# A change to a kernel

A Trainium2 kernel in raw Bass. Each change is traced through the code before it is run; then its result is given, and at the end why.

## The inputs

From the reference program:

~~~python
kernel_name = 'mk_conv_attn_hybrid_d2_conv_nhwc256_r2_b9772a'
~~~

The reference program's inputs, by name, type and shape:

~~~text
x: float32 [8, 32, 32, 128]
L0_conv_dw1: float32 [128]
L0_conv_pw1: float32 [128, 128]
L0_conv_b1: float32 [128]
L0_conv_dw2: float32 [128]
L0_conv_pw2: float32 [128, 128]
L0_conv_b2: float32 [128]
L0_conv_gamma: float32 [1]
L1_attn_W_in: float32 [584, 128]
L1_attn_conv_w: float32 [320, 4]
L1_attn_conv_b: float32 [320]
L1_attn_dt_bias: float32 [8]
L1_attn_A_log: float32 [8]
L1_attn_Dp: float32 [8]
L1_attn_gnorm_w: float32 [256]
L1_attn_norm_w: float32 [128]
L1_attn_W_out: float32 [128, 256]
L1_ffn_router_w: float32 [8, 128]
L1_ffn_w1: float32 [8, 341, 128]
L1_ffn_w2: float32 [8, 128, 341]
L1_ffn_w3: float32 [8, 341, 128]
~~~

## The kernel

This version passes the check below. Parts that the changes do not touch are left out, as marked.

~~~python
import concourse.bass as bass
from concourse import mybir
from contextlib import ExitStack
def conv_attn_ssm_moe(nc, x, xT, dw1, pw1, b1, dw2, pw2, b2, gamma, w_zdt, w_xbc, conv_w, conv_b,
                      dt_bias, a_log, d_skip, gnorm_w, norm_w, w_outT, routerT, w1T, w3T, w2T, out):
    fp32, bf16, f32r = mybir.dt.float32, mybir.dt.bfloat16, mybir.dt.float32r
    ALU, ACT, AX = mybir.AluOpType, mybir.ActivationFunctionType, mybir.AxisListType
    P = 128
    TILES = x.shape[0] // P
    NT = 8
    SEQ = NT * P
    C = x.shape[1]
    H, HD, NS = 8, 32, 32
    DI = H * HD
    TAPS = 4
    LAG = 5
    ATANH = [1.0, 0.33333157962211934, 0.20012429465084794, 0.1398064909942622, 0.14087686162896493]
    E, TOP = 8, 2
    HID = w1T.shape[2]
    HC = [(P * k, min(P, HID - P * k)) for k in range(-(-HID // P))]
# ... lines 21 to 26 stand in the diff
    PAD = TOP * TOKENS
    LN_EPS, RMS_EPS, FLT_EPS = 1e-5, 1e-5, 1.1920928955078125e-07
    ctx = ExitStack()
    with ctx:
        def sb(name, shape, dt=fp32):
            return ctx.enter_context(nc.sbuf_tensor(name, shape, dt))
# ... lines 33 to 38 left out
        tri = sb("tri", [P, P])
        ones = sb("ones", [P, P])
# ... lines 41 to 52 left out
        XT, X = sb("XT", [P, SEQ]), sb("X", [P, NT, C])
        QH, QL = sb("QH", [P, SEQ], f32r), sb("QL", [P, SEQ], f32r)
        V = sb("V", [P, NT, C])
# ... lines 56 to 66 left out
        SX = sb("SX", [P, 2, 3, 2 * P])
# ... lines 68 to 85 left out
        SQ, SS = sb("SQ", [P, DI]), sb("SS", [P, 1])
        RY = sb("RY", [P, 2, 2])
        YT = sb("YT", [P, 2, P])
        T2 = sb("T2", [P, TILES, C])
        BN2, MV2 = sb("BN2", [P, NT, 6]), sb("MV2", [P, NT, 2])
        rs2 = sb("rs2", [P, 3, NT])
        XA = sb("XA", [P, TOP, NT, ROW])
        VT = sb("VT", [P, 4 * P])
        rT = sb("rT", [P, 64])
        LG, PB, OHS, SA, PM = (sb(n, [P, NT, E]) for n in ("LG", "PB", "OHS", "SA", "PM"))
# ... lines 96 to 99 left out
        r8 = sb("r8", [P, 6, NT])
        PCT = sb("PCT", [P, 2, NT, E])
        OFF = sb("OFF", [P, NT + 1, E])
        iota8, ebase = sb("iota8", [P, E]), sb("ebase", [P, E])
        TOK = sb("TOK", [P, NT])
        SLF = sb("SLF", [P, TOP, NT])
        SL = sb("SL", [P, TOP, NT], mybir.dt.uint32)
        ZT = sb("ZT", [P, 2 * E, ROW])
        ZI = sb("ZI", [P, E], mybir.dt.uint32)
        pidx = sb("pidx", [P, 1])
# ... lines 110 to 116 stand in the diff
        TBI = sb("TBI", [P, 2, SLOTS + 1], mybir.dt.int32)
        W1, W3 = sb("W1", [P, E * HID]), sb("W3", [P, E * HID])
        W2 = sb("W2", [P, E, len(HC), C])
        GX = sb("GX", [P, GROUP, ROW])
# ... lines 121 to 123 left out
        HT = V[:].rearrange("p t c -> p (t c)")[:, 0:2 * len(HC) * P].rearrange("p (a k t) -> p a k t", a=2, t=P)
        YE = sb("YE", [P, GROUP, C])
        DIX = sb("DIX", [P, GROUP, 1], mybir.dt.uint32)
        GATE = sb("GATE", [P, GROUP, 1])
        xg = nc.dram_tensor("rows_by_expert", [E * REGION + E * P, ROW], fp32, kind="Internal").ap()
        yg = nc.dram_tensor("results_by_choice", [PAD + 2 * E * P, C], fp32, kind="Internal").ap()
        pX, pY = ps("pX", [P, 2 * 512]), ps("pY", [P, 2 * 512])
        pa, pb, pc, pd = (ps(n, [P, 512]) for n in ("pa", "pb", "pc", "pd"))
        S = {}
# ... lines 133 to 136 left out
        def s(name):
            if name not in S:
                S[name] = sem(name)
            return S[name]
        def upto(eng, name, base, c):
            if not isinstance(base, int):
                eng.wait_ge(s(name), base + c)
            elif base + c > 0:
                eng.wait_ge(s(name), min(base + c, TILES))
        def apart(eng):
            eng.sem_inc(s("apart"), 1)
        class Steps:
            def __init__(self, eng, name, base, c, tiles, per_tile):
                self.eng, self.sem, self.n = eng, s(name), 0
                self.start, self.total = base * per_tile + c * per_tile, tiles * per_tile
            def then(self, ins, last=False):
                self.n += 1
                assert self.n < self.total
                if last:
                    ins.then_inc(self.sem, self.total - self.n + 1)
                    self.n = self.total
                else:
                    ins.then_inc(self.sem, 1)
                self.eng.wait_ge(self.sem, self.start + self.n)
        def there(base, c):
            return not isinstance(base, int) or 0 <= base + c < TILES
        block = ctx.enter_context(nc.Block())
        def batches(eng, step):
            for i in range(2 * NT):
                step(i // NT * NT, i % NT)
# ... lines 167 to 173 stand in the diff
        def _(sp):
            def load(dst, src):
                sp.dma_start(dst, src).then_inc(s("loaded"), 16)
            row = lambda v, n: v.rearrange("(a n) -> a n", a=1).broadcast_to([P, n])
            sp.dma_start(XT[:], xT[0:P, :]).then_inc(s("xT_loaded"), 16)
            xtok = x.rearrange("(t p) c -> p t c", p=P)
            for h in range(2):
                half = slice(h * NT // 2, (h + 1) * NT // 2)
                sp.dma_start(X[:, half, :], xtok[:, half, :]).then_inc(s(f"x{h}_loaded"), 16)
# ... lines 183 to 188 left out
            sp.wait_ge(s("zeroed"), 1)
            load(cw[:, 0:2, :], conv_w[0:2 * P, :].rearrange("(m p) k -> p m k", p=P))
            load(cw[0:2 * NS, 2, :], conv_w[2 * P:, :])
            for m in range(3):
                part = conv_b[m * P:min((m + 1) * P, DI + 2 * NS)]
# ... lines 194 to 200 left out
            def load_expert(dst, src):
                sp.dma_start(dst, src).then_inc(s("experts_loaded"), 16)
# ... lines 203 to 206 left out
            def step(base):
                upto(sp, "t_ready", base, NT // 2)
                sp.dma_start(X[:, 0:NT // 2, :], xtok[:, bass.ds(base + NT, NT // 2), :]).then_inc(s("x0_loaded"), 16)
                upto(sp, "projected", base, NT)
                sp.dma_start(XT[:], xT[bass.ds(base * 16 + P, P), :]).then_inc(s("xT_loaded"), 16)
                upto(sp, "t_ready", base, NT)
                sp.dma_start(X[:, NT // 2:, :], xtok[:, bass.ds(base + NT + NT // 2, NT // 2), :]).then_inc(s("x1_loaded"), 16)
            step(0)
            with sp.Fori(NT, TILES - 2 * NT + 1, NT) as base:
# ... lines 216 to 228 stand in the diff
                    sp.wait_ge(s("gxt_ps"), t + j + 1 - GROUP)
                    sp.wait_ge(s("dix_ready"), t + j + 1 - GROUP)
# ... lines 231 to 237 stand in the diff
                sp.wait_ge(s(f"ye{j}_scattered"), 16 // GROUP * SLOTS)
            def y_load(b):
                for c_ in range(TOP):
                    src = yg[bass.ds(b * NT * P + c_ * TOKENS, NT * P), :].rearrange("(t p) c -> p t c", p=P)
                    sp.dma_start(Y01[b % len(Y01)][c_], src).then_inc(s(f"y{b % len(Y01)}_loaded"), 16)
            for b in range(TILES // NT):
                if b >= len(Y01):
                    sp.wait_ge(s("added"), b + 1 - len(Y01))
                y_load(b)
        @block.tensor
        def _(pe):
            mm = nc.tensor.matmul
# ... lines 250 to 257 left out
            def rows_of_x(base, grp):
                upto(pe, "xa_ready", base, 4 * grp - 4)
                upto(pe, "st_ready", base, 2)
                upto(pe, "yo_ready", base, 2)
                if grp:
                    upto(pe, "lg_ready", base, -4)
                for j in range(4):
                    last = nc.tensor.transpose(pd[:, P * j:P * j + P], XA[:, 0, 4 * grp + j, 0:C], ident[:])
                last.then_inc(s("vT_ps"), 4)
            def logits(base, grp):
                upto(pe, "vT_ready", base, 4 * grp - 4)
# ... lines 269 to 274 stand in the diff
                front_a, front_b = i % 2 == 1 and there(base, fa), i % 2 == 0 and there(base, fb)
                decays = i % 2 == 1 and there(base, k)
                par, half = (k // 2) % 2, k % 2
                tk = slice(P * half, P * half + P)
# ... lines 279 to 298 left out
                if front_b:
                    upto(pe, "xnT_ready", base, fb + 2)
                    upto(pe, "t2_ready", base, e)
                    mm(pb[:, 0:DI + H], XNT[:, 0:P], wz[:], start=True, stop=True).then_inc(s("z_ps"), 1)
                    upto(pe, "st_ready", base, k)
                    upto(pe, "yo_ready", base, k)
                    mm(pd[:, 0:DI + H], XNT[:, P:2 * P], wz[:], start=True, stop=True).then_inc(s("z_ps"), 1)
# ... lines 306 to 392 left out
                if front_a:
# ... lines 394 to 399 left out
                    mm(pY[:, 0:256], wx[:, 2 * P:3 * P], XNT[:], start=True, stop=True).then_inc(s("xbc2_ps"), 2)
                if there(base, k):
# ... lines 402 to 407 left out
                    if i == 7 and there(base, -NT):
                        upto(pe, "lg_ready", base, 0)
                    if k % NT != 0:
                        mm(pd[:, 0:DI], CTP[:, par, tk], ST[:], start=True, stop=True)
                    last = mm(pd[:, DI:2 * DI], BNAT[:], XW[:], start=k % NT == 0, stop=True, skip_group_check=True)
                    last.then_inc(s("state_ps"), 1)
# ... lines 414 to 422 stand in the diff
                    mm(pc[:, 0:64], tri[:], AD[:], start=True, stop=True, skip_group_check=True)
                    mm(pc[:, 64:128], ones[:], AD[:], start=True, stop=True, skip_group_check=True).then_inc(s("cum_ps"), 2)
            pe.wait_ge(s("q_setup"), 1)
            pe.wait_ge(s("xT_loaded"), 16)
            project_q()
# ... lines 428 to 434 stand in the diff
                nc.tensor.transpose(pa[:, 0:P], GX[:, j, 0:C], ident[:]).then_inc(s("gxt_ps"), 1)
            def experts_of(t):
                packed = pe.value_load(TBI[0:1, 1, bass.ds(t, 1)], min_val=0, max_val=E ** DIGITS - 1)
                return [packed // E ** j % E for j in range(DIGITS)]
            def hidden(n, par, expert, between):
                pe.wait_ge(s("gxt_ready"), n)
                cols = bass.ds(expert * HID, HID)
                mm(pX[:, 512 * par:512 * par + HID], GXT[:, par, :], W1[:, cols], start=True, stop=True).then_inc(s("h1_ps"), 1)
                between()
                mm(pY[:, 512 * par:512 * par + HID], GXT[:, par, :], W3[:, cols], start=True, stop=True).then_inc(s("h3_ps"), 1)
            def hidden_T(n, par):
                pe.wait_ge(s("hh_ready"), n)
                if not (isinstance(n, int) and n == 1):
                    pe.wait_ge(s("hT_ready"), n - 1)
                for k, (h0, hn) in enumerate(HC):
                    last = nc.tensor.transpose(pc[0:hn, P * k:P * k + P], HH[:, par, h0:h0 + hn], ident[:])
# ... lines 451 to 460 stand in the diff
                for j in range(GROUP):
                    def between():
                        if not (isinstance(t, int) and t + j == SLOTS - 1):
                            x_T(t, j + 1)
                        if not (isinstance(t, int) and t + j == 0):
                            hidden_T(t + j, (j - 1) % 2)
# ... lines 467 to 475 stand in the diff
            result(SLOTS - 1, 0, experts[0])
            hidden_T(SLOTS, 1)
            result(SLOTS, 1, experts[1])
        @block.scalar
        def _(act):
            A = nc.scalar.activation
# ... lines 482 to 489 left out
            def step(base, i):
# ... lines 491 to 495 left out
                if decays:
                    upto(act, "cum1", base, k + 2)
                    A(ECUM[:, kpar], CT[:, 0:16].rearrange("p (a b) -> p a b", a=2), ACT.Exp)
                    A(ETOT[:, kpar], CT[:, 64:80].rearrange("p (a b) -> p a b", a=2), ACT.Exp).then_inc(s("ecum_ready"), 2)
                    upto(act, "sx_ready", base, k + 2)
                    A(CTP[0:NS, kpar, :], SX[NS:2 * NS, kpar, 2, :], ACT.Copy).then_inc(s("bc_ready"), 2)
                    upto(act, "dec_in", base, k + 2)
                    A(DEC[:, kpar], R1b[:], ACT.Exp).then_inc(s("dec_exp"), 2)
                if there(base, o):
                    upto(act, "pT_ps", base, o + 1)
                    upto(act, "o_ps", base, o)
                    A(PT[:], pY[:], ACT.Copy).then_inc(s("pt_act"), 1)
                if decays:
                    upto(act, "ct3_ps", base, k + 2)
                    A(CT3[0:48, kpar, :], pb[:, :].bitcast(bf16)[0:48, 0:P], ACT.Copy)
                    A(NCT3[0:48, kpar, :], pb[:, :].bitcast(bf16)[0:48, 0:P], ACT.Copy, scale=-1.0).then_inc(s("ct3_ready"), 2)
# ... lines 512 to 532 left out
                if there(base, i):
# ... lines 534 to 536 left out
                    A(PR[:], pX[:], ACT.Exp, bias=NM[:, i:i + 1], accum_out=RS[:, i:i + 1]).then_inc(s("exp_ready"), 1)
                if there(base, e):
                    upto(act, "yg_ready", base, e + 1)
                    upto(act, "sst_ready", base, e)
                    A(SQ[:], YG[:], ACT.Square, accum_out=SS[:]).then_inc(s("ss_ready"), 1)
                    upto(act, "yT_ps", base, e + 1)
                    A(YT[:].rearrange("p a b -> p (a b)"), pb[:, 0:DI], ACT.Copy).then_inc(s("yT_ready"), 1)
                if front_a:
                    upto(act, "xnT_ps", base, fa + 2)
                    A(XNT[:], pc[:, 0:2 * P], ACT.Copy).then_inc(s("xnT_ready"), 2)
                if there(base, k):
                    upto(act, "d_ps", base, k + 1)
                    A(ED[:].rearrange("p h t -> p (h t)"), pY[:], ACT.Exp).then_inc(s("expD_ready"), 1)
# ... lines 550 to 553 left out
                if i == 7 and there(base, -NT):
                    rows_of_x(base, 1)
                    upto(act, "xa_ready", base, 0)
                    A(XA[:, 1, :, 0:C], XA[:, 0, :, 0:C], ACT.Copy).then_inc(s("xa_copied"), NT)
# ... lines 558 to 561 left out
                if front_a:
                    fo = (fa % NT) * P + TAPS - 1
                    upto(act, "xbc01_ps", base, fa + 2)
                    A(XBC[:, 0:2, fo:fo + 256], pc[:].rearrange("p (m t) -> p m t", m=2), ACT.Copy).then_inc(s("xbc01_evac"), 2)
                    upto(act, "xbc2_ps", base, fa + 2)
                    A(XBC[:, 2, fo:fo + 256], pY[:, 0:256], ACT.Copy).then_inc(s("xbc2_evac"), 2)
                    upto(act, "xbc2_evac", base, fa + 2)
                    upto(act, "sx_ready", base, fa)
                    for m in range(3):
                        last = A(CV[:, m, :], XBC[:, m, fo:fo + 256], ACT.Identity, bias=cb[:, m:m + 1], scale=cw[:, m, 3:4])
                        if m == 1:
                            last.then_inc(s("cv01_evac"), 2)
                    last.then_inc(s("cv_evac"), 2)
                if i == 6 and there(base, -NT):
# ... lines 576 to 585 stand in the diff
                    A(V[:].rearrange("p j c -> p (j c)"), pX[:], ACT.Copy).then_inc(s("v_copied"), NT)
                if front_b:
                    upto(act, "conv_ready", base, fb + 2)
                    upto(act, "sx_ready", base, fb)
# ... lines 590 to 595 stand in the diff
                A(VT[:], pd[:], ACT.Copy).then_inc(s("vT_ready"), 4)
            act.wait_ge(s("qps"), NT)
            take_q()
            act.wait_ge(s("loaded"), 16 * NLOAD)
            A(hrow[:, 1, :], hrow[:, 1, :], ACT.Exp).then_inc(s("a_exp"), 1)
            batches(act, step)
            def rows_T(n, par):
                act.wait_ge(s("gxt_ps"), n)
                A(GXT[:, par, :], pa[:, 0:P], ACT.Copy).then_inc(s("gxt_ready"), 1)
            def silu(n, par):
                act.wait_ge(s("h1_ps"), n)
                A(SH[:, par, :], pX[:, 512 * par:512 * par + HID], ACT.Silu).then_inc(s("silu_ready"), 1)
            def gate(t, j):
                n = t + j + 1
                act.wait_ge(s("y_ps"), n)
# ... lines 611 to 617 stand in the diff
                        rows_T(t + j + 2, (j + 1) % 2)
                    silu(t + j + 1, j % 2)
                    if j >= 2:
# ... lines 621 to 630 stand in the diff
                gate(SLOTS - GROUP, GROUP - j)
            for b in range(TILES // NT):
                tiles = slice(b * NT, b * NT + NT)
                act.wait_ge(s("added"), b + 1)
                act.dma_start(out.rearrange("(t p) c -> p t c", p=P)[:, tiles, :], T2[:, tiles, :]).then_inc(s("stored"), 16)
            act.wait_ge(s("stored"), 16 * (TILES // NT))
        @block.gpsimd
        def _(pool):
# ... lines 639 to 660 left out
            g.memset(EXPERT[:], 0.0).then_inc(s("iotas"), 1)
            g.memset(ZT[:], 0.0).then_inc(s("zt_ready"), 1)
# ... lines 663 to 667 left out
            g.iota(TB[:, 0, 0:2 * E], [[P, 2 * E]], base=PAD, channel_multiplier=1, **lazy).then_inc(s("iotas"), 1)
            pool.wait_ge(s("iotas"), 2)
            pool.wait_ge(s("zt_ready"), 1)
            g.tensor_copy(ZT[:, :, C + 1], TB[:, 0, 0:2 * E]).then_inc(s("zt_ready"), 1)
            g.tensor_scalar(ebase[:], iota8[:], float(REGION), -1.0, ALU.mult, ALU.add).then_inc(s("iotas"), 1)
            def norm_for_experts(base):
                upto(pool, "mv2_ready", base, 0)
                steps = Steps(pool, "norm2_steps", base, -NT, NT, 1)
# ... lines 676 to 680 left out
                g.tensor_scalar(rs2[:, 2, :], rs2[:, 0, :], -1.0, 1.0, ALU.mult, ALU.mult).then_inc(s("rstd2_ready"), NT)
            def step(base, i):
                o, k, e = i - 1, i - LAG, i - LAG - 1
                fn = i - 2
                par, half = (k // 2) % 2, k % 2
                if there(base, k):
                    b3 = lambda t: t[:, par, half, :, None].broadcast_to([P, H, HD])
                    v3 = lambda t: t[:, 0:DI].rearrange("p (h d) -> p h d", h=H)
                    if k % NT != 0:
                        upto(pool, "st_ready", base, k)
                        upto(pool, "ecum_ready", base, k + 1)
                        g.tensor_tensor(v3(STE)[0:NS], v3(ST)[0:NS], ETOT[0:NS, par, half, :, None].broadcast_to([NS, H, HD]), ALU.mult).then_inc(s("ste_ready"), 1)
# ... lines 693 to 705 left out
                if there(base, e):
# ... lines 707 to 709 left out
                    g.tensor_scalar(RY[:, 0, 0:1], SS[:], 1.0 / DI, RMS_EPS, ALU.mult, ALU.add).then_inc(s("sst_ready"), 1)
# ... lines 711 to 715 left out
                if 3 <= i <= 5 and there(base, -2 * NT):
                    if i == 3:
                        upto(pool, "slots_ready", base, -NT)
                        upto(pool, "xb_ready", base, -NT)
# ... lines 720 to 726 stand in the diff
                    mean, var = MV[:, fn % NT:fn % NT + 2, 0], MV[:, fn % NT:fn % NT + 2, 1]
                    upto(pool, "mv_ready", base, fn + 2)
                    steps = Steps(pool, "norm_steps", base, fn, 2, 2)
                    upto(pool, "tr_ready", base, fn)
                    apart(pool)
# ... lines 732 to 734 left out
                    steps.then(g.tensor_tensor(st[:, 4, 0:4], st[:, 0, 0:4], mhalf[:, 0:1].broadcast_to([P, 4]), ALU.pow), True)
                    apart(pool)
                    g.tensor_scalar(st[:, 6, 0:2], st[:, 4, 0:2], 1.0, 1.0, ALU.mult, ALU.add)
                    g.tensor_tensor(st[:, 5, 0:4].rearrange("p (a b) -> p a b", a=2), st[:, 4, 0:4].rearrange("p (a b) -> p a b", a=2),
                                    st[:, 2, None, 0:2].broadcast_to([P, 2, 2]), ALU.mult).then_inc(s("norm_ready"), 2)
# ... lines 740 to 754 stand in the diff
        def _(dve):
            v = nc.vector
            tt, ts, stt = v.tensor_tensor, v.tensor_scalar, v.scalar_tensor_tensor
# ... lines 758 to 762 left out
            def route_a(base):
                bc = lambda a: a[:, :, None].broadcast_to([P, NT, E])
                steps = Steps(dve, "route_a_steps", base, -2 * NT, NT, 4)
                then = steps.then
                v.tensor_copy(XA[:, 0, :, C + 1], TOK[:])
                ts(XA[:, 1, :, C + 1], TOK[:], float(TOKENS), None, ALU.add)
                upto(dve, "pexp_ready", base, -NT)
                then(v.tensor_reduce(r8[:, 1, :], PB[:], AX.X, ALU.add))
# ... lines 771 to 801 stand in the diff
                for c_ in range(TOP):
# ... lines 803 to 808 stand in the diff
                front_a, front_b = i % 2 == 1 and there(base, fa), i % 2 == 0 and there(base, fb)
                decays = i % 2 == 1 and there(base, k)
                par, half = (k // 2) % 2, k % 2
                fpar = (fb // 2) % 2
                b3 = lambda t: t[:, par, half, :, None].broadcast_to([P, H, HD])
# ... lines 814 to 819 left out
                if decays:
                    upto(dve, "th_ready", base, k + 2)
                    stt(SX[:, par].rearrange("p a b -> p (a b)"), TH[:].rearrange("p a b -> p (a b)"), 1.0, CV[:].rearrange("p a b -> p (a b)"), ALU.add, ALU.mult).then_inc(s("sx_ready"), 2)
# ... lines 823 to 825 left out
                    tt(R1b[:], p3(64), CUM, ALU.subtract).then_inc(s("dec_in"), 2)
                    upto(dve, "cum2", base, k + 2)
                    tt(R1[:], CUM, C3[:, 0], ALU.subtract).then_inc(s("cum3"), 2)
# ... lines 829 to 831 left out
                    tt(C3[:, 2], R1[:], C3[:, 1], ALU.subtract).then_inc(s("c3_ready"), 2)
# ... lines 833 to 839 left out
                if there(base, i):
                    upto(dve, "s_ready", base, i + 1)
                    v.tensor_reduce(NM[:, i:i + 1], pX[:], AX.X, ALU.max, negate=True).then_inc(s("nm_ready"), 1)
                if front_b:
                    for j in range(2):
                        bank = (pb, pd)[j]
                        upto(dve, "tz_ready", base, fb + j + 1)
                        stt(SZ[:, fpar, j, :], TZ[:, j, :], 1.0, bank[:, 0:DI], ALU.add, ALU.mult).then_inc(s("sz_ready"), 1)
                        tt(dts[:, 0, j, :], bank[:, DI:DI + H], hrow[:, 0, :], ALU.add).then_inc(s("u_ready"), 1)
                    upto(dve, "u_ready", base, fb + 2)
                    stt(dts[:, 1], dts[:, 0], -1.0, dts[:, 0], ALU.mult, ALU.min).then_inc(s("nau_ready"), 2)
                    ts(dts[:, 3], dts[:, 0], 0.0, None, ALU.max)
                    upto(dve, "conv_tap2", base, fb + 2)
                    steps = Steps(dve, "softplus_steps", base, fb, 2, 8)
                    upto(dve, "enau_ready", base, fb + 2)
                    ts(dts[:, 4], dts[:, 2], 2.0, None, ALU.add).then_inc(s("e2_ready"), 2)
# ... lines 856 to 869 left out
                if there(base, k):
# ... lines 871 to 873 left out
                    tt(v3(XDT[:, k % 2, :]), v3(pa), b3(DT), ALU.mult).then_inc(s("xdt_ready"), 1)
                if front_b:
                    steps.then(tt(dts[:, 6], dts[:, 5], dts[:, 5], ALU.mult))
# ... lines 877 to 885 stand in the diff
                    steps.then(stt(dts[:, 8], dts[:, 7], ATANH[3], dts[:, 6], ALU.add, ALU.mult))
                    conv(1, 1)
                    steps.then(stt(dts[:, 7], dts[:, 8], ATANH[2], dts[:, 6], ALU.add, ALU.mult))
                    conv(1, 2).then_inc(s("conv_tap1"), 2)
                    steps.then(stt(dts[:, 8], dts[:, 7], ATANH[1], dts[:, 6], ALU.add, ALU.mult))
# ... lines 891 to 895 left out
                if there(base, o):
                    upto(dve, "rcp_ready", base, o + 1)
                    ts(RG[:, o % NT:o % NT + 1], RG[:, o % NT:o % NT + 1], pcol[:, 4:5], None, ALU.mult).then_inc(s("rg_ready"), 1)
                if front_b:
                    upto(dve, "cum_ps", base, fb)
                    stt(AD[:, 0:16].rearrange("p (a b) -> p a b", a=2), DT[:, fpar], -1.0, hrow[:, 1:2, :].broadcast_to([P, 2, H]), ALU.mult, ALU.mult).then_inc(s("ad_ready"), 2)
                if there(base, k):
# ... lines 903 to 905 left out
                    tt(M[:], ED[:], GT[:, None, :].broadcast_to([P, H, P]), ALU.mult).then_inc(s("m_ready"), 1)
                if there(base, o):
# ... lines 908 to 914 left out
                    stt(TA[:, o % NT, :], pa[:, 0:C], RG[:, o % NT:o % NT + 1], X[:, o % NT, :], ALU.mult, ALU.add).then_inc(s("t_ready"), 1)
                if there(base, e):
# ... lines 917 to 920 left out
                    stt(t2, pb[:, 0:C], RY[:, 1, 0:1], TR[:, e % NT, :], ALU.mult, ALU.add).then_inc(s("t2_ready"), 1)
# ... lines 922 to 942 left out
                if front_b:
                    upto(dve, "cum_ps", base, fb + 2)
                    upto(dve, "dec_exp", base, fb)
                    v.tensor_copy(CT[:], pc[:, 0:P]).then_inc(s("cum1"), 2)
                if i == 2 and there(base, -2 * NT):
                    upto(dve, "places_ps", base, -NT)
                    v.tensor_copy(PCT[:].rearrange("p m a b -> p (m a b)"), pc[:, P:2 * P]).then_inc(s("places_read"), NT)
                if there(base, k) and k % NT != 0:
                    upto(dve, "state_ps", base, k + 1)
                    upto(dve, "y2_ready", base, k)
                    tt(v3(YO), v3(pd), b3(ECUM), ALU.mult).then_inc(s("yo_ready"), 1)
# ... lines 954 to 959 left out
                if there(base, k):
                    if k % NT != 0:
                        upto(dve, "ste_ready", base, k + 1)
                        tt(ST[0:NS, :], STE[0:NS, :], pd[0:NS, DI:2 * DI], ALU.add).then_inc(s("st_ready"), 1)
                    else:
                        upto(dve, "state_ps", base, k + 1)
# ... lines 966 to 975 stand in the diff
            dve.wait_ge(s("q_loaded"), 16 * 5)
            ts(pw1s[:], pw1s[:], pcol[:, 0:1], None, ALU.mult)
            ts(pw2s[:], pw2s[:], pcol[:, 1:2], None, ALU.mult).then_inc(s("q_setup"), 1)
# ... lines 979 to 987 left out
            ts(cb[:], cb[:], 0.5, None, ALU.mult)
            for m in range(2):
                last = ts(wo[:, m, :], wo[:, m, :], gw[:, m:m + 1], None, ALU.mult)
            for m in range(2):
# ... lines 992 to 1028 stand in the diff
                tt(HH[:, par, :], SH[:, par, :], pY[:, 512 * par:512 * par + HID], ALU.mult).then_inc(s("hh_ready"), 1)
            def turned(n, par):
                dve.wait_ge(s("hT_ps"), n)
                v.tensor_copy(HT[:, par].rearrange("p k t -> p (k t)"), pc[:, 0:P * len(HC)]).then_inc(s("hT_ready"), 1)
            def take_gates(t, j):
# ... lines 1034 to 1037 left out
                v.tensor_copy(GATE[:, j, :], GX[:, j, C:C + 1]).then_inc(s("dix_ready"), 1)
            def group(t):
                for j in range(GROUP):
                    if not (isinstance(t, int) and t + j == 0):
# ... lines 1042 to 1049 stand in the diff
            for b in range(TILES // NT):
                dve.wait_ge(s(f"y{b % len(Y01)}_loaded"), 16 * TOP * (b // len(Y01) + 1))
                tiles = T2[:, b * NT:b * NT + NT, :]
                tt(Y01[b % len(Y01)][0], Y01[b % len(Y01)][0], Y01[b % len(Y01)][1], ALU.add).then_inc(s("y_added"), 1)
                dve.wait_ge(s("y_added"), b + 1)
                tt(tiles, tiles, Y01[b % len(Y01)][0], ALU.add).then_inc(s("added"), 1)
# ... lines 1056 to 1092 left out
~~~

## The check

Each version is built for the chip and then run in the instruction-level simulator with its race detector on. The run must end, and the outputs must be finite and agree with the reference within bounds. A version can fail by a data race, a semaphore race, a deadlock, NaN or inf, wrong values, a read of memory that it has not written, or a refusal by the build. The simulator fills memory that was never written with NaN and refuses most reads of bytes that still belong to an earlier tile.

## Change 1, to the kernel above

~~~diff
--- before.py
+++ after.py
@@ -21,6 +21,9 @@
     TOKENS = TILES * P
     REGION = TOKENS + P
     SLOTS = TOP * TILES + E
+    EARLY = TILES - 2 * NT
+    FULL = TOP * EARLY - E
+    LATE = 44
     ROW = C + 2
     GROUP = 4
     DIGITS = GROUP + 2
@@ -110,7 +113,8 @@
         NTE, CTE = sb("NTE", [P, E]), sb("CTE", [P, E])
         NTI = sb("NTI", [P, E], mybir.dt.int32)
         itile = sb("itile", [P, SLOTS])
-        GE = SX[:].rearrange("p a m t -> p (a m t)")[:, 0:SLOTS * E].rearrange("p (t e) -> p t e", e=E)
+        GE = sb("GE", [P, FULL, E])
+        PRE = sb("PRE", [P, E + 1])
         TB = sb("TB", [P, 3, SLOTS])
         EXPERT = sb("EXPERT", [P, SLOTS + DIGITS])
         DIGS = sb("DIGS", [P, SLOTS + 1])
@@ -167,7 +171,7 @@
             with eng.Fori(2 * NT, TILES - 2 * NT + 1, NT) as base:
                 for i in range(NT):
                     step(base, i)
-            for i in range(3 * NT - 1):
+            for i in range(2 * NT - 2):
                 step(TILES - NT + i // NT * NT, i % NT)
         NLOAD = 2 + 3 + 2 + 3 + 3 + 2 + 1 + 1
         @block.sync
@@ -216,13 +220,8 @@
                 step(base)
             sp.wait_ge(s("zt_ready"), 2)
             sp.dma_start(xg[E * REGION:, :].rearrange("(t p) c -> p t c", p=P), ZT[:, E:, :]).then_inc(s("filled_up"), 16)
-            sp.wait_ge(s("zi_ready"), 1)
-            for x_ in range(E):
-                row = sp.value_load(ZI[0:1, x_:x_ + 1], min_val=x_ * REGION, max_val=x_ * REGION + TOKENS)
-                sp.dma_start(xg[bass.ds(row, P), :], ZT[:, x_, :]).then_inc(s("filled_up"), 16)
-            sp.wait_ge(s("table_ready"), 1)
-            sp.wait_ge(s("scattered"), 16 * TOP * TILES)
-            sp.wait_ge(s("filled_up"), 16 * (E + 1))
+            sp.wait_ge(s("table0_ready"), 1)
+            sp.wait_ge(s("scattered"), 16 * TOP * EARLY)
             def fetch(t, j):
                 row = sp.value_load(TBI[0:1, 0, bass.ds(t + j, 1)], min_val=0, max_val=E * REGION + (E - 1) * P)
                 if not (isinstance(t, int) and t == 0):
@@ -231,7 +230,17 @@
                 sp.dma_start(GX[:, j, :], xg[bass.ds(row, P), :]).then_inc(s(f"gx{j}_loaded"), 16)
             for j in range(GROUP):
                 fetch(0, j)
-            with sp.Fori(GROUP, SLOTS - GROUP + 1, GROUP) as t:
+            with sp.Fori(GROUP, FULL - GROUP + 1, GROUP) as t:
+                for j in range(GROUP):
+                    fetch(t, j)
+            sp.wait_ge(s("zi_ready"), 1)
+            for x_ in range(E):
+                row = sp.value_load(ZI[0:1, x_:x_ + 1], min_val=x_ * REGION, max_val=x_ * REGION + TOKENS)
+                sp.dma_start(xg[bass.ds(row, P), :], ZT[:, x_, :]).then_inc(s("filled_up"), 16)
+            sp.wait_ge(s("table1_ready"), 1)
+            sp.wait_ge(s("scattered_late"), 16 * TOP * (TILES - EARLY))
+            sp.wait_ge(s("filled_up"), 16 * (E + 1))
+            with sp.Fori(FULL, SLOTS - GROUP + 1, GROUP) as t:
                 for j in range(GROUP):
                     fetch(t, j)
             for j in range(GROUP):
@@ -269,6 +278,22 @@
                 for j in range(4):
                     last = mm(pd[:, 64 * j:64 * j + 64], VT[:, P * j:P * j + P], rT[:], start=True, stop=True, skip_group_check=True)
                 last.then_inc(s("logits_ps"), 4)
+            def places(bank):
+                for m, l in enumerate((tri, ones)):
+                    last = mm(bank[:, 128 + 64 * m:192 + 64 * m], l[:], OHS[:].rearrange("p a b -> p (a b)"), start=True, stop=True, skip_group_check=True)
+                last.then_inc(s("places_ps"), NT)
+            def late(n):
+                if n == 3:
+                    rows_of_x(TILES, 0)
+                if n == 4:
+                    logits(TILES, 0)
+                if n == 6:
+                    rows_of_x(TILES, 1)
+                if n == 7:
+                    logits(TILES, 1)
+                if n == 15:
+                    pe.wait_ge(s("onehot_ready"), TILES)
+                    places(pd)
             def step(base, i):
                 o, k, e = i - 1, i - LAG, i - LAG - 1
                 fa, fb = i - 3, i - 4
@@ -414,9 +439,7 @@
                 if i == 2 and there(base, -2 * NT):
                     upto(pe, "onehot_ready", base, -NT)
                     upto(pe, "y2_ready", base, e + 1)
-                    for m, l in enumerate((tri, ones)):
-                        last = mm(pc[:, 128 + 64 * m:192 + 64 * m], l[:], OHS[:].rearrange("p a b -> p (a b)"), start=True, stop=True, skip_group_check=True)
-                    last.then_inc(s("places_ps"), NT)
+                    places(pc)
                 if front_b:
                     upto(pe, "ad_ready", base, fb + 2)
                     upto(pe, "y2_ready", base, e + 1)
@@ -428,7 +451,7 @@
             pe.wait_ge(s("consts"), 1)
             batches(pe, step)
             pe.wait_ge(s("experts_loaded"), 16 * 5)
-            pe.wait_ge(s("table_ready"), 1)
+            pe.wait_ge(s("table0_ready"), 1)
             def x_T(t, j):
                 j, t = j % GROUP, t + j // GROUP * GROUP
                 pe.wait_ge(s(f"gx{j}_loaded"), t * 4 + 16)
@@ -451,10 +474,10 @@
                 last.then_inc(s("hT_ps"), 1)
             def result(n, par, expert):
                 pe.wait_ge(s("hT_ready"), n)
-                if not isinstance(n, int) or n > 2:
-                    pe.wait_ge(s("ye_ready"), n - 2)
+                if not isinstance(n, int) or n > 1:
+                    pe.wait_ge(s("ye_ready"), n - 1)
                 for k, (h0, hn) in enumerate(HC):
-                    last = mm((pd, pb)[par][:, 0:C], HT[0:hn, par, k, :], W2[0:hn, bass.ds(expert, 1), k, :], start=k == 0, stop=k == len(HC) - 1)
+                    last = mm(pb[:, 0:C], HT[0:hn, par, k, :], W2[0:hn, bass.ds(expert, 1), k, :], start=k == 0, stop=k == len(HC) - 1)
                 last.then_inc(s("y_ps"), 1)
             def group(t):
                 experts = experts_of(t)
@@ -467,9 +490,15 @@
                     hidden(t + j + 1, j % 2, experts[2 + j], between)
                     if not (isinstance(t, int) and t + j < 2):
                         result(t + j - 1, j % 2, experts[j])
+                    if isinstance(t, int) and t < LATE:
+                        late(t + j)
             x_T(0, 0)
-            group(0)
-            with pe.Fori(GROUP, SLOTS - 2 * GROUP + 1, GROUP) as t:
+            for t in range(0, LATE, GROUP):
+                group(t)
+            with pe.Fori(LATE, FULL - GROUP + 1, GROUP) as t:
+                group(t)
+            pe.wait_ge(s("table1_ready"), 1)
+            with pe.Fori(FULL, SLOTS - 2 * GROUP + 1, GROUP) as t:
                 group(t)
             group(SLOTS - GROUP)
             experts = experts_of(SLOTS)
@@ -576,10 +605,7 @@
                     upto(act, "rstd2_ready", base, 0)
                     if not (isinstance(base, int) and base == NT):
                         act.wait_ge(s("scattered"), base * (16 * TOP) - 16 * TOP * NT)
-                    for j in range(NT):
-                        last = A(XA[:, 0, j, 0:C], T2[:, bass.ds(base - NT + j, 1), :].rearrange("p a c -> p (a c)"), ACT.Identity, bias=rs2[:, 2, j:j + 1], scale=rs2[:, 1, j:j + 1])
-                        if j % 4 == 3:
-                            last.then_inc(s("xa_ready"), 4)
+                    normed(base, range(NT))
                 if i == 0 and there(base, 0):
                     upto(act, "projected", base, NT)
                     upto(act, "o_ps", base, 0)
@@ -590,6 +616,26 @@
                     A(TH[:], CV[:], ACT.Tanh).then_inc(s("th_ready"), 2)
                 if i == 0 and there(base, -2 * NT):
                     upto(act, "lsub_ready", base, -NT)
+                    A(PB[:], LG[:], ACT.Exp).then_inc(s("pexp_ready"), NT)
+            def normed(base, tiles):
+                for j in tiles:
+                    last = A(XA[:, 0, j, 0:C], T2[:, bass.ds(base - NT + j, 1), :].rearrange("p a c -> p (a c)"), ACT.Identity, bias=rs2[:, 2, j:j + 1], scale=rs2[:, 1, j:j + 1])
+                    if j % 4 == 3:
+                        last.then_inc(s("xa_ready"), 4)
+            def late(n):
+                if n == 0:
+                    act.wait_ge(s("rstd2_ready"), TILES)
+                    act.wait_ge(s("scattered_late"), 16 * TOP * NT)
+                if n < 4:
+                    normed(TILES, range(2 * n, 2 * n + 2))
+                if n == 3:
+                    rows_of_x(TILES, 0)
+                if n == 6:
+                    rows_of_x(TILES, 1)
+                if n == 8:
+                    A(XA[:, 1, :, 0:C], XA[:, 0, :, 0:C], ACT.Copy).then_inc(s("xa_copied"), NT)
+                if n == 9:
+                    act.wait_ge(s("lsub_ready"), TILES)
                     A(PB[:], LG[:], ACT.Exp).then_inc(s("pexp_ready"), NT)
             def rows_of_x(base, grp):
                 upto(act, "vT_ps", base, 4 * grp - 4)
@@ -611,7 +657,7 @@
                 act.wait_ge(s("dix_ready"), n)
                 if not (isinstance(t, int) and t == 0):
                     act.wait_ge(s(f"ye{j}_scattered"), t * 4)
-                A(YE[:, j, :], (pd, pb)[j % 2][:, 0:C], ACT.Copy, scale=GATE[:, j, 0:1]).then_inc(s("ye_ready"), 1)
+                A(YE[:, j, :], pb[:, 0:C], ACT.Copy, scale=GATE[:, j, 0:1]).then_inc(s("ye_ready"), 1)
             def group(t):
                 for j in range(GROUP):
                     if not (isinstance(t, int) and t + j == SLOTS - 1):
@@ -621,10 +667,13 @@
                         gate(t, j - 2)
                     elif not (isinstance(t, int) and t == 0):
                         gate(t - GROUP, GROUP + j - 2)
+                    if isinstance(t, int) and t < LATE:
+                        late(t + j)
             A(SS[:], SS[:], ACT.Silu)
             rows_T(1, 0)
-            group(0)
-            with act.Fori(GROUP, SLOTS - 2 * GROUP + 1, GROUP) as t:
+            for t in range(0, LATE, GROUP):
+                group(t)
+            with act.Fori(LATE, SLOTS - 2 * GROUP + 1, GROUP) as t:
                 group(t)
             group(SLOTS - GROUP)
             for j in (2, 1):
@@ -720,7 +769,7 @@
                         upto(pool, "xa_copied", base, -NT)
                         apart(pool)
                     for j in range((0, 6, 10)[i - 3], (6, 10, 16)[i - 3]):
-                        scatter_rows(j)
+                        scatter_rows(j, "scattered_late" if isinstance(base, int) and base == TILES else "scattered")
                 if i == 5 and there(base, -NT) and not last_norm:
                     norm_for_experts(base)
                 if i % 2 == 0 and there(base, fn):
@@ -740,15 +789,27 @@
                 if i == 0 and there(base, 0):
                     upto(pool, "v_copied", base, NT)
                     g.tensor_tensor(V[:], V[:], b2b[:, None, :].broadcast_to([P, NT, C]), ALU.add).then_inc(s("v_ready"), NT)
-            def scatter_rows(j):
-                g.indirect_dma_start(xg, bass.IndirectOffsetOnAxis(ap=SL[:, j // NT, j % NT:j % NT + 1], axis=0), XA[:, j // NT, j % NT, :], None).then_inc(s("scattered"), 16)
+            def scatter_rows(j, done="scattered"):
+                g.indirect_dma_start(xg, bass.IndirectOffsetOnAxis(ap=SL[:, j // NT, j % NT:j % NT + 1], axis=0), XA[:, j // NT, j % NT, :], None).then_inc(s(done), 16)
             pool.wait_ge(s("loaded"), 16 * NLOAD)
             batches(pool, step)
             def put(t, j):
                 pool.wait_ge(s("ye_ready"), t + j + 1)
                 apart(pool)
                 g.indirect_dma_start(yg, bass.IndirectOffsetOnAxis(ap=DIX[:, j, :], axis=0), YE[:, j, :], None).then_inc(s(f"ye{j}_scattered"), 16)
-            with pool.Fori(0, SLOTS - GROUP + 1, GROUP) as t:
+            def late(n):
+                if n == 20:
+                    pool.wait_ge(s("slots_ready"), TILES)
+                    pool.wait_ge(s("xb_ready"), TILES)
+                    pool.wait_ge(s("xa_copied"), TILES)
+                    apart(pool)
+                if 20 <= n and n % 4 != 3 and 3 * (n // 4) - 15 + n % 4 < TOP * NT:
+                    scatter_rows(3 * (n // 4) - 15 + n % 4, "scattered_late")
+            for t in range(0, LATE, GROUP):
+                for j in range(GROUP):
+                    put(t, j)
+                    late(t + j)
+            with pool.Fori(LATE, SLOTS - GROUP + 1, GROUP) as t:
                 for j in range(GROUP):
                     put(t, j)
         @block.vector
@@ -771,31 +832,37 @@
                 then(v.reciprocal(r8[:, 2, :], r8[:, 1, :]))
                 then(ts(TOK[:], TOK[:], float(NT * P), None, ALU.add))
                 then(tt(PB[:], PB[:], bc(r8[:, 2, :]), ALU.mult))
+                yield
                 apart(dve)
                 for j in range(NT):
                     last = v.max(M8[:, j, :], PB[:, j, :])
                 then(last)
+                yield
                 apart(dve)
                 for j in range(NT):
                     last = v.max_index(IX[:, j, :], M8[:, j, :], PB[:, j, :])
                 then(last)
+                yield
                 then(tt(r8[:, 3, :], M8[:, :, 0], M8[:, :, 1], ALU.add))
                 then(ts(r8[:, 4, :], r8[:, 3, :], 1e-9, None, ALU.add))
                 then(v.reciprocal(r8[:, 5, :], r8[:, 4, :]))
                 for c_ in range(TOP):
                     last = tt(XA[:, c_, :, C], M8[:, :, c_], r8[:, 5, :], ALU.mult)
                 last.then_inc(s("xb_ready"), NT)
+                yield
                 then(v.tensor_copy(IXF[:], IX[:, :, 0:TOP]))
                 for c_ in range(TOP):
                     last = tt(OH[:, c_], iota8[:, None, :].broadcast_to([P, NT, E]), bc(IXF[:, :, c_]), ALU.is_equal)
                 then(last, True)
                 tt(OHS[:], OH[:, 0], OH[:, 1], ALU.add).then_inc(s("onehot_ready"), NT)
+                yield
             def route_b(base):
                 steps = Steps(dve, "route_b_steps", base, -2 * NT, NT, 4)
                 then = steps.then
                 upto(dve, "places_read", base, -NT)
                 for j in range(NT):
                     then(tt(OFF[:, j + 1, :], OFF[:, j, :], PCT[:, 1, j, :], ALU.add))
+                yield
                 then(tt(SA[:], PCT[:, 0], OFF[:, 0:NT, :], ALU.add))
                 then(v.tensor_copy(OFF[:, 0, :], OFF[:, NT, :]))
                 then(tt(SA[:], SA[:], ebase[:, None, :].broadcast_to([P, NT, E]), ALU.add))
@@ -803,6 +870,7 @@
                     then(tt(PM[:], OH[:, c_], SA[:], ALU.mult))
                     then(v.tensor_reduce(SLF[:, c_, :], PM[:], AX.X, ALU.add), c_ == TOP - 1)
                 v.tensor_copy(SL[:], SLF[:]).then_inc(s("slots_ready"), NT)
+                yield
             def step(base, i):
                 o, k, e = i - 1, i - LAG, i - LAG - 1
                 fa, fb = i - 3, i - 4
@@ -877,9 +945,11 @@
                 if i == 7 and there(base, -NT):
                     take_logits(base, 0)
                 if i == 1 and there(base, -2 * NT):
-                    route_a(base)
+                    for _ in route_a(base):
+                        pass
                 if i == 3 and there(base, -2 * NT):
-                    route_b(base)
+                    for _ in route_b(base):
+                        pass
                 if front_b:
                     steps.then(ts(dts[:, 7], dts[:, 6], ATANH[4], None, ALU.mult))
                     conv(1, 0)
@@ -966,10 +1036,14 @@
                         v.tensor_copy(ST[0:NS, :], pd[0:NS, DI:2 * DI]).then_inc(s("st_ready"), 1)
                         v.nop().then_inc(s("yo_ready"), 1)
                 if i == 7 and there(base, -NT):
-                    upto(dve, "lg_ready", base, 0)
-                    v.tensor_reduce(r8[:, 0, :], LG[:], AX.X, ALU.max).then_inc(s("lmax_ready"), NT)
-                    upto(dve, "lmax_ready", base, 0)
-                    tt(LG[:], LG[:], r8[:, 0, :, None].broadcast_to([P, NT, E]), ALU.subtract).then_inc(s("lsub_ready"), NT)
+                    subtract_max(base)
+                if isinstance(base, int) and TILES - NT <= base and 4 <= i + base - (TILES - NT) < 12:
+                    next(first_table)
+            def subtract_max(base):
+                upto(dve, "lg_ready", base, 0)
+                v.tensor_reduce(r8[:, 0, :], LG[:], AX.X, ALU.max).then_inc(s("lmax_ready"), NT)
+                upto(dve, "lmax_ready", base, 0)
+                tt(LG[:], LG[:], r8[:, 0, :, None].broadcast_to([P, NT, E]), ALU.subtract).then_inc(s("lsub_ready"), NT)
             def take_logits(base, grp):
                 upto(dve, "logits_ps", base, 4 * grp - 4)
                 v.tensor_copy(LG[:, 4 * grp:4 * grp + 4, :], pd[:, 0:256].rearrange("p (j w) -> p j w", j=4)[:, :, 0:E]).then_inc(s("lg_ready"), 4)
@@ -992,37 +1066,81 @@
                 last = tt(diagD[:, m, :].rearrange("p (h d) -> p h d", d=HD), ident[:].rearrange("p (h d) -> p h d", d=HD),
                           hrow[:, 2, 4 * m:4 * m + 4, None].broadcast_to([P, 4, HD]), ALU.mult)
             last.then_inc(s("setup"), 1)
+            def table(part):
+                n, first = (FULL, SLOTS - FULL)[part], FULL * part
+                here = slice(first, first + n)
+                steps = Steps(dve, f"table{part}_steps", 0, 0, 1, 64)
+                then = steps.then
+                runs = OFF[:, 0, :]
+                if part == 0:
+                    dve.wait_ge(s("iotas"), 3)
+                dve.wait_ge(s("slots_ready"), TILES if part else EARLY)
+                if part:
+                    then(tt(NTE[:], runs, ebase[:], ALU.add))
+                    then(ts(NTE[:], NTE[:], pidx[:, 0:1], 1.0, ALU.add, ALU.add))
+                    v.tensor_copy(ZI[:], NTE[:]).then_inc(s("zi_ready"), 1)
+                    dve.wait_ge(s("zi_ready"), 1)
+                then(ts(NTE[:], runs, 1.0 / P, ((P - 1) / P if part else 0.0) - 63.5 / P, ALU.mult, ALU.add))
+                then(v.tensor_copy(NTI[:], NTE[:]))
+                then(v.tensor_copy(NTE[:], NTI[:]))
+                if part:
+                    then(tt(CTE[:], NTE[:], PRE[:, 0:E], ALU.subtract))
+                else:
+                    then(v.tensor_copy(CTE[:], NTE[:]))
+                yield
+                for x_ in range(1, E):
+                    then(tt(CTE[:, x_:x_ + 1], CTE[:, x_ - 1:x_], CTE[:, x_:x_ + 1], ALU.add))
+                if part:
+                    then(tt(NTE[:], NTE[:], PRE[:, 1:E + 1], ALU.subtract))
+                else:
+                    then(ts(CTE[:], CTE[:], float(FULL), None, ALU.min))
+                    v.memset(PRE[:, E:], 0.0)
+                    v.tensor_copy(PRE[:, 0:1], CTE[:, 0:1])
+                    then(tt(PRE[:, 1:E], CTE[:, 1:E], CTE[:, 0:E - 1], ALU.subtract))
+                    then(v.tensor_copy(NTE[:], PRE[:, 0:E]))
+                yield
+                by = lambda a: a[:, None, :].broadcast_to([P, n, E])
+                then(tt(GE[:, 0:n], itile[:, 0:n, None].broadcast_to([P, n, E]), by(CTE), ALU.is_ge))
+                yield
+                then(v.tensor_reduce(TB[:, 0, here], GE[:, 0:n], AX.X, ALU.add))
+                yield
+                then(tt(GE[:, 0:n], GE[:, 0:n], by(NTE), ALU.mult))
+                yield
+                then(v.tensor_reduce(TB[:, 1, here], GE[:, 0:n], AX.X, ALU.add))
+                yield
+                then(tt(TB[:, 1, here], itile[:, 0:n], TB[:, 1, here], ALU.subtract))
+                if part:
+                    then(ts(TB[:, 1, here], TB[:, 1, here], PRE[:, 0:1], float(P), ALU.add, ALU.mult))
+                else:
+                    then(ts(TB[:, 1, here], TB[:, 1, here], float(P), None, ALU.mult))
+                then(stt(TB[:, 2, here], TB[:, 0, here], float(REGION), TB[:, 1, here], ALU.mult, ALU.add))
+                then(ts(EXPERT[:, 2 + first:2 + first + n], TB[:, 0, here], float(E - 1), None, ALU.min))
+                yield
+                m = n + 1 if part else n - GROUP + 1
+                then(v.tensor_copy(DIGS[:, first:first + m], EXPERT[:, DIGITS - 1 + first:DIGITS - 1 + first + m]))
+                for j in range(DIGITS - 2, -1, -1):
+                    then(stt(DIGS[:, first:first + m], DIGS[:, first:first + m], float(E), EXPERT[:, j + first:j + first + m], ALU.mult, ALU.add))
+                v.tensor_copy(TBI[:, 0, here], TB[:, 2, here])
+                v.tensor_copy(TBI[:, 1, first:first + m], DIGS[:, first:first + m]).then_inc(s(f"table{part}_ready"), 1)
+                yield
+            last_a, last_b, first_table, last_table = route_a(TILES + NT), route_b(TILES + NT), table(0), table(1)
             batches(dve, step)
-            steps = Steps(dve, "table_steps", 0, 0, 1, 64)
-            then = steps.then
-            runs = OFF[:, 0, :]
-            dve.wait_ge(s("iotas"), 3)
-            dve.wait_ge(s("route_b_steps"), 4 * TILES)
-            dve.wait_ge(s("slots_ready"), TILES)
-            then(tt(NTE[:], runs, ebase[:], ALU.add))
-            then(ts(NTE[:], NTE[:], pidx[:, 0:1], 1.0, ALU.add, ALU.add))
-            v.tensor_copy(ZI[:], NTE[:]).then_inc(s("zi_ready"), 1)
-            dve.wait_ge(s("zi_ready"), 1)
-            then(ts(NTE[:], runs, 1.0 / P, (P - 1) / P - 63.5 / P, ALU.mult, ALU.add))
-            then(v.tensor_copy(NTI[:], NTE[:]))
-            then(v.tensor_copy(NTE[:], NTI[:]))
-            then(v.tensor_copy(CTE[:, 0:1], NTE[:, 0:1]))
-            for x_ in range(1, E):
-                then(tt(CTE[:, x_:x_ + 1], CTE[:, x_ - 1:x_], NTE[:, x_:x_ + 1], ALU.add))
-            by = lambda a: a[:, None, :].broadcast_to([P, SLOTS, E])
-            then(tt(GE[:], itile[:, :, None].broadcast_to([P, SLOTS, E]), by(CTE), ALU.is_ge))
-            then(v.tensor_reduce(TB[:, 0, :], GE[:], AX.X, ALU.add))
-            then(tt(GE[:], GE[:], by(NTE), ALU.mult))
-            then(v.tensor_reduce(TB[:, 1, :], GE[:], AX.X, ALU.add))
-            then(tt(TB[:, 1, :], itile[:], TB[:, 1, :], ALU.subtract))
-            then(ts(TB[:, 1, :], TB[:, 1, :], float(P), None, ALU.mult))
-            then(stt(TB[:, 2, :], TB[:, 0, :], float(REGION), TB[:, 1, :], ALU.mult, ALU.add))
-            then(ts(EXPERT[:, 2:2 + SLOTS], TB[:, 0, :], float(E - 1), None, ALU.min))
-            then(v.tensor_copy(DIGS[:], EXPERT[:, DIGITS - 1:DIGITS + SLOTS]))
-            for j in range(DIGITS - 2, -1, -1):
-                then(stt(DIGS[:], DIGS[:], float(E), EXPERT[:, j:j + SLOTS + 1], ALU.mult, ALU.add))
-            v.tensor_copy(TBI[:, 0, 0:SLOTS], TB[:, 2, :])
-            v.tensor_copy(TBI[:, 1, :], DIGS[:]).then_inc(s("table_ready"), 1)
+            def late(n):
+                if n == 4:
+                    take_logits(TILES, 0)
+                if n == 7:
+                    take_logits(TILES, 1)
+                if n == 8:
+                    subtract_max(TILES)
+                if 10 <= n < 15:
+                    next(last_a)
+                if n == 16:
+                    dve.wait_ge(s("places_ps"), TILES)
+                    v.tensor_copy(PCT[:].rearrange("p m a b -> p (m a b)"), pd[:, P:2 * P]).then_inc(s("places_read"), NT)
+                if 17 <= n < 19:
+                    next(last_b)
+                if 20 <= n < 28:
+                    next(last_table)
             def gated(n, par):
                 dve.wait_ge(s("silu_ready"), n)
                 dve.wait_ge(s("h3_ps"), n)
@@ -1042,8 +1160,11 @@
                         turned(t + j, (j - 1) % 2)
                     gated(t + j + 1, j % 2)
                     take_gates(t, j)
-            group(0)
-            with dve.Fori(GROUP, SLOTS - 2 * GROUP + 1, GROUP) as t:
+                    if isinstance(t, int) and t < LATE:
+                        late(t + j)
+            for t in range(0, LATE, GROUP):
+                group(t)
+            with dve.Fori(LATE, SLOTS - 2 * GROUP + 1, GROUP) as t:
                 group(t)
             group(SLOTS - GROUP)
             turned(SLOTS, 1)
~~~

### Trace

1. Hunks in order.
- Constants: EARLY = TILES-16, FULL = 2·EARLY-8 = SLOTS-48, LATE = 44.
- `GE` leaves its view of `SX` and becomes `[P, FULL, E]`. `PRE [P, E+1]` is new.
- The tail of `batches` shrinks from 3·NT-1 to 2·NT-2 steps.
- SP waits `table0_ready` and `scattered`, fetches FULL slots, then fills, waits `table1_ready`, `scattered_late`, `filled_up`, and fetches the rest.
- PE: `places(bank)`, `late(n)` on `pd`; `result` uses only `pb`; groups below LATE are unrolled.
- ACT: `normed`, `late`, `gate` reads `pb`.
- Pool: the last two scatter batches count on `scattered_late`.
- DVE: `route_a`, `route_b` become generators; `table(0)` runs in the batch tail, `table(1)` in `late`.

2. Which steps vanish? The tail now runs base TILES-8 with i=0..7 and base TILES with i=0..5. k = i-5 reaches TILES-1 at i=4, and e = i-6 reaches it at i=5. Scan and T2 therefore finish. The Pool norm at i=5 remains, subject to `last_norm`, whose definition is left out. What vanishes is i=6,7 at TILES and i=0..6 at TILES+8: norm rows, two logit groups, the copy of XA[:,0] to XA[:,1], the max subtraction, exp, route_a, places, route_b, scatters. Each has an entry in a `late`.

3. Generator counts. `route_a` yields 5 times, for n=10..14. `route_b` yields 2, for n=17,18. `table` yields after CTE, prefix/PRE, GE, reduce, multiply, reduce, EXPERT and end: 8. These match indices 4..11 in `step` and n=20..27. No StopIteration and no unfinished tail.

4. Does `table(0)` see the right OFF? At base TILES-8, i=3, `route_b` ends with `slots_ready` = TILES-16 = EARLY. The first part runs at i=4 and reads `runs` only there. The next `route_b`, at index 11, rewrites OFF later on the same engine, after `then` has waited.

5. Are the first FULL slots full of early rows? r/128 - 63.5/128 with r = 128q+m rounds to q for m=0..127, a floor. The sum of floors exceeds 2·EARLY-8, since at most 8·127 rows are remainders. CTE clamped at FULL thus ends exactly at FULL, and PRE sums to FULL. Each chosen block holds only rows of early tiles.

6. Part 1 arithmetic. The number is ceil(r/128), m=0 giving q+0.496 and m=1 giving q+0.504. CTE is the prefix of ceil_e - PRE_e. NTE is ceil_e - PRE_{e+1}, which looks shifted. For expert x the row block is i - Σ_{e<x}(ceil_e - PRE_{e+1}) + PRE_0 = i - Σ_{e<x}(ceil_e - PRE_e) + PRE_x. That is right. PRE[E] = 0 comes from the memset. Real late blocks number at least 2·TILES-FULL = 40 of 48, so padding is at most 8 blocks, inside the E·P extra rows.

7. Digits. Part 0 has m = FULL-3, so the highest EXPERT index is FULL-4+5 = FULL+1, the last one written. Part 1 has m=49 and reaches SLOTS+5, inside SLOTS+DIGITS, zeroed by the memset that `iotas` covers. DIGS FULL-3..FULL-1 is unwritten, and the loops load only t multiple of 4 (TILES is a multiple of 8). `experts_of(SLOTS)` finds TBI[SLOTS] written.
GE in part 1 uses 48 rows, so FULL ≥ 48 means TILES ≥ 44. TILES is not printed. The old `GE` view fits SX's 1536 floats only for SLOTS ≤ 192, TILES ≤ 92; with TILES = 64, FULL is 88 and GE is 2,816 bytes. The SBUF total cannot be formed.

8. Semaphore totals. `scattered` gets 32·EARLY: Pool's base TILES batch (int) goes to `scattered_late`. ACT's i=6 wait at base TILES-8 needs 32·(TILES-16), exactly the total. ACT `late(0)` waits `scattered_late` 256, and the next 256 increments follow `slots_ready` TILES, itself behind that wait. SP waits 512. Pool indices: n=20→0, 22→2, 24→3, 40→15, 41→16 excluded, so all sixteen go out.

9. PSUM. Does `pd` collide? MoE results now use `pb` alone. In `late`, the transposes wait `st_ready`, `yo_ready`; group 1 waits `lg_ready` TILES-4; `places(pd)` waits `onehot_ready`, downstream of both logit reads. DVE reads at n=16 after `places_ps` TILES. For `pb`, `result(n)` waits `ye_ready` n-1, so the ACT read of the preceding result is complete. The first result waits `hT_ready` 1, behind DVE's last T2 read on a strict FIFO queue.
Early use of `pa` by `x_T(0,0)`: XDT's read of `pa` at i=4 lies before the YG→yT chain that PE meets at i=5. The lines between are partly left out.

10. Deadlock of the one-bank result? PE at slot s wants `ye_ready` s-2, given by ACT at slot s-1. That needs gxt_ps s+1, h1_ps s, y_ps s-2, all from PE slot s-1. At the end, result(SLOTS) wants SLOTS-1 from gate(SLOTS-4,2), which needs nothing of PE beyond result(SLOTS-1). No cycle.
Late chain: PE 3 needs ACT 1; ACT 3 needs PE 3; PE 4 needs ACT 3; DVE 4 needs PE 4; PE 6 needs DVE 4 and ACT 3; ACT 6 needs PE 6; PE 7, DVE 7, DVE 8, ACT 9, DVE 10..14, PE 15, DVE 16 follow. Pool 20 needs DVE 18. Every edge points to an equal or earlier slot, and within a slot `late` comes after the ordinary work. PE's x_T for slot FULL needs SP's second part: DVE 27 and Pool 40, both earlier than FULL if FULL ≥ 44.

11. Removed wait: ACT's copy of XA[:,0] to XA[:,1] lost `upto(act, "xa_ready", base, 0)`. Is the same-engine read ordered? ACT at n=6 waits `vT_ps` TILES, and PE raised it after waiting `xa_ready` TILES. The write's completion is therefore known through PE. The write of XA[:,1] is behind the 256 wait.
`route_a` writes TOK into XA before its `pexp_ready` wait. DVE has already taken logits that derive from ACT's wait on the prior scatters, so this closes too. SL at n=18 is covered by the same chain. `route_b_steps` at 4·TILES is gone, but each `then` in `route_b` waits, and `slots_ready` TILES remains.

12. DRAM: early fetches of `xg` run beside late scatters. Rows differ, by step 5: fetched blocks lie below each early run count, late rows at or above it. The filler starts at the final run count. The passing code already let filler writes at run-time rows go unordered with scatters, so run-time addresses alone did not trip the detector. `put` writes `yg`, a separate tensor.

13. Unrolling adds value_loads on PE: 11 for groups, 2 loops, 2 at the end, 15 in all. SP already traced 16 in the passing code. Register limits are not stated by the Trainium skill.

14. Weighing: no fault follows from the printed lines. The riskiest new access is the early `xg` fetch while late scatters are in flight, closed by `ts(CTE[:], CTE[:], float(FULL), None, ALU.min)` on floored counts with the wait for `scattered` at 16·TOP·EARLY. Remaining doubt rests on left-out lines, SBUF space and registers. The forecast is a pass.

Verdict before the run: it passes the check (chance of passing: 79 in 100).

### Result

The version failed with a data race.

~~~text
RaceCondition: Single-core race (core 0)
READ(SS) without proper synchronization with prior op WRITE(SS) which is Activation instruction #1201, but this READ is only synchronized with Activation instructions through #1200.
Prior Instruction I-7741 : ACT Activation wait:S[sst_ready]>=63 out=[dt.float32@SQ_set:[[256, 128], [1, 256]], dt.float32@SS_set:[[1, 128], [1, 1]]] in=[dt.float32@YG_set:[[256, 128], [1, 256]], 0, 1, 0] func=ActivationFunctionType.Square  update:S[ss_ready]++1
Current Instruction I-7744 : ACT Activation out=[dt.float32@SS_set:[[1, 128], [1, 1]]] in=[dt.float32@SS_set:[[1, 128], [1, 1]], 0, 1, 0] func=ActivationFunctionType.Silu 
~~~

## Trying a fix

The message names two ACT instructions. I-7741 is the Square with `accum_out=SS[:]`; it waits for `sst_ready` 63 and raises `ss_ready`. I-7744 is `A(SS[:], SS[:], ACT.Silu)`, which carries no wait. The ACT clock known there ends at #1200, one short of the Square's #1201. The shortened `batches` tail sets this off: base TILES now ends at i=5, where e = TILES-1, so the last Square stands in the last step and only the YT copy follows it. The removed steps contained waits that likely covered it. The Silu also overwrites `SS`, which Pool reads in `g.tensor_scalar(RY[:, 0, 0:1], SS[:], ...)` before raising `sst_ready`. A repair needs both completions: `ss_ready` TILES for the read and `sst_ready` TILES for the overwrite. Waits directly before the Silu supply them and keep the short tail.

~~~diff
--- before.py
+++ after.py
@@ -670,4 +670,6 @@
                     if isinstance(t, int) and t < LATE:
                         late(t + j)
+            act.wait_ge(s("ss_ready"), TILES)
+            act.wait_ge(s("sst_ready"), TILES)
             A(SS[:], SS[:], ACT.Silu)
             rows_T(1, 0)
~~~

Each semaphore rises by one per tile, so both reach TILES and no later increment follows. Pool's last `sst_ready` depends on the last Square, already issued, so the waits close no cycle. They order the read after the Square and the write after Pool's read. The remaining risk is a second fault that this one hid: another first access after the short tail, an aliased buffer in left-out lines, or a race in the late routing. That keeps the chance moderate. Chance of passing: 72 in 100.

The patched version passed the check.

The run confirms that with both waits the check passes and that no second fault shows; the patched version was not run on a chip. It does not show either wait alone to be needed: if Pool's left-out wait covers `ss_ready`, `sst_ready` implies it. The patch cures the fault, and only holds the Silu and ACT's later work until Pool has read the last `SS`. That the removed steps' waits covered it rests in part on left-out lines: ACT's wait is printed, its chain back to `SS` is not.

## Why change 1 failed

The rule is that, off TensorE, issue order on one engine does not finish a write before the next instruction reads it. The Trainium skill's VectorE page (VectorE: DVE Perf Modes) records a ScalarE accumulator output read stale by the next operation.

Before the change the tail went on to i=6, where ACT waited `upto(act, "rstd2_ready", base, 0)`. That is likely downstream of `RY`, whose input is `SS`, so it would have covered both the Square and Pool's read.

A stale read by the Silu alone looks harmless, as it is likely a table warm-up. The write is not: nothing printed orders it after Pool's read, so a chip could scale the last tile by a wrong RMS statistic (not run).

The trace in hindsight. The place no step visited is `A(SS[:], SS[:], ACT.Silu)`, printed as context in the ACT hunk. Step 2 had the needed number, the last step in which e runs. It listed the work that vanishes and looked for its replacement in `late`, as if the waits inside it protected only that work. Reading on in ACT's code from that step leads straight to the Silu, and Pool's read of `SS`, printed beside its `sst_ready` increment, gives the second conflict.

Step 11 asked the right same-engine question, but only for `XA`. Step 14 therefore ranked the `xg` fetch as riskiest, and its "no fault follows from the printed lines" is false: the last Square, the shortened tail and the Silu without a wait are all printed. Step 7 left TILES open; the message's 63 is TILES-1, so TILES is 64, FULL is 88 and the `GE` size is as stated.

To carry over. When a loop tail is cut short, take each engine's last remaining accesses and check them against the first instructions after the loop, both for same-engine writes, accumulator outputs among them, and for other engines' pending reads and writes, since the removed steps' waits may have ordered them.
